# A change to a kernel

A Trainium2 kernel in raw Bass. Each change is traced through the code before it is run; then its result is given, and at the end why.

## The inputs

From the reference program:

~~~python
kernel_name = 'mk_flamingo_gated_d1_seqx_r8_3669c9'
~~~

The reference program's inputs, by name, type and shape:

~~~text
x: float32 [32, 128, 128]
ctx_1024: float32 [32, 120, 128]
mask_SxS2_ik0: int32 [128, 120]
g_xattn: float32 [1]
g_ffn: float32 [1]
L0_xattn_Wq: float32 [128, 128]
L0_xattn_bq: float32 [128]
L0_xattn_Wk: float32 [128, 128]
L0_xattn_bk: float32 [128]
L0_xattn_Wv: float32 [128, 128]
L0_xattn_bv: float32 [128]
L0_xattn_Wo: float32 [128, 128]
L0_xattn_bo: float32 [128]
L0_ffn_gate_w: float32 [128, 8]
L0_ffn_gate_b: float32 [8]
L0_ffn_w1: float32 [8, 128, 512]
L0_ffn_b1: float32 [8, 512]
L0_ffn_w2: float32 [8, 512, 128]
L0_ffn_b2: float32 [8, 128]
~~~

## The kernel

This version passes the check below. Parts that the changes do not touch are left out, as marked.

~~~python
from contextlib import ExitStack
import concourse.bass as bass
from concourse import mybir
F32 = mybir.dt.float32
F32R = mybir.dt.float32r
BF16 = mybir.dt.bfloat16
I32 = mybir.dt.int32
U32 = mybir.dt.uint32
ALU = mybir.AluOpType
ACT = mybir.ActivationFunctionType
AX_X = mybir.AxisListType.X
B, LQ, D = 32, 128, 128
LK = 120
NH, DK = 16, 8
NE, FF = 8, 512
NC = FF // 128
GB = 4
NG = B // GB
HG = 4
NHG = NH // HG
NP = GB * NHG
TOK = GB * LQ
KEYS = GB * LK
EPS = 1e-5
MASKED = -float(2 ** 100)
QUAD = 32
NR = GB * NG + 6
EXTRAS = {0: (("V", 0), ("C", 1)), 1: (("K", 1), ("PROJ", -1)),
          2: (("Z", 1), ("Q", 1)), 3: (("Z2", -1), ("GATE", -1))}
FIRST = ("C", "K", "Z", "Q", "V")
SB = (5, 1, 2)
NB = len(SB)
SB0 = [sum(SB[:b]) for b in range(NB)]
LAST = [SB0[b] + SB[b] for b in range(NB)]
TS = 256
TH = TS // 128
FULL = [(2 * n * TOK - NE * (TS - 1)) // TS for n in LAST[:-1]]
HS = 128
SINGLES = NE + 1
PAIRED = ((2 * NG * TOK + NE * (HS - 1)) // HS - SINGLES + 1) // 2
NTB = [n - b for n, b in zip(FULL + [PAIRED], [0] + FULL)] + [SINGLES]
UNIT = [TS] * NB + [HS]
NPH = len(NTB)
NTM = max(NTB)
CAP = NG * TOK
NJ = CAP // TS
ROWS = NE * CAP + NE * TS
W_B1 = FF + NC * D
W_B2 = W_B1 + NC
WROW = W_B2 + D
NW = 6
NZ = 6
ROUTE_1, ROUTE = 4, 17
R_COUNT = 10
R_POS = 13
NTAB = 12
ZW, Z_TOK, Z_EXP = D + 4, D, D + 1
NYO = 10
NDP = NYO + 6
TRASH = 2 + NDP * TS
UB = GB // 2
NU = B // UB
NYG = 6
NPT = 8
ZROW = 8 * ZW
NIT = 48
LEAD = TH + 1
OPENING = ((-2, (0, 1)), (-1, (2,)))
CA = NC // TH
PAIRS = 4
DRAIN_PAIRS = {32: 4, 33: 3, 34: 2, 35: 3, 36: 2, 37: 2}
NEVER = 10 ** 6
def tile_order():
    pairs = NTB[NB - 1]
    run = -(-pairs // ((SINGLES + 1) // 2))
    order, single = [(b, i) for b in range(NB - 1) for i in range(NTB[b])], 0
    for i in range(pairs):
        order.append((NB - 1, i))
        if i % run == run - 1:
            two = range(single, min(single + 2, SINGLES))
            order += [(NB, c) for c in two]
            single += len(two)
    return order + [(NB, c) for c in range(single, SINGLES)]
TILES = tile_order()
NT = len(TILES)
def halves(n):
    return UNIT[TILES[n][0]] // HS
HALF = [(n, r) for n in range(NT) for r in range(halves(n))]
NH2 = len(HALF)
HALF0 = [HALF.index((n, 0)) for n in range(NT)] + [NH2]
SUBS = 2 * (NH2 + TH)
def round_plan():
    subs, k, j = {}, B, 0
    while j < SUBS and k < NR:
        n = 2 * DRAIN_PAIRS.get(k, PAIRS)
        subs[k] = list(range(j, min(j + n, SUBS)))
        j, k = j + n, k + 1
    return subs
PLAN = round_plan()
OPEN = B - 1
ROUND_OF = {j: k for k, js in PLAN.items() for j in js}
PLANNED = len(ROUND_OF)
BEHIND = {1 + n: key for n, key in enumerate([(0, 4)] + [(1, part) for part in range(5)])}
BEHIND.update({PLANNED // 2 + n: key for n, key in enumerate([(2, part) for part in range(5)] + [(3, part) for part in range(4)])})
BESIDE = {n: (NG - 3, 4 + n) for n in range(GB)}
BESIDE.update({6 + n: (NG - 2, n) for n in range(2 * GB)})
BESIDE.update({16 + n: (NG - 1, n) for n in range(2 * GB)})
ROOT_AT = 6
FIRST_SUB = min(PLAN, default=B)
LAST_U = min(NHG * (FIRST_SUB - 1) + 1, NHG * B - 1)
STEPS = [o[0] for o in OPENING] + list(range(SUBS // 2))
STEP = {i: m for m, i in enumerate(STEPS)}
def rows_in(i):
    if i < 0:
        return dict(OPENING)[i]
    return (i + LEAD,) if i + LEAD < NH2 else ()
def rows_out(i):
    return i - TH if i >= TH else None
def chunks(i):
    n, r = HALF[i]
    each = NC // halves(n)
    return range(r * each, (r + 1) * each)
ZT_THROUGH = [sum(1 for i in STEPS[:m + 1] if rows_in(i)) for m in range(len(STEPS))]
YO_THROUGH = [sum(1 for i in STEPS[:m + 1] if rows_out(i) is not None) for m in range(len(STEPS))]
H_THROUGH = [sum(len(chunks(i)) for i in range(a + 1)) for a in range(NH2)]
def send_plan():
    plan, sent = {}, 0
    for i in range(NH2 + TH):
        most = (i % 4 == 1) if i in BESIDE else 1 if i <= max(BESIDE) else 1 + (i % 3 == 0)
        made = max(i - TH + 1, 0)
        n = made - sent if i == NH2 + TH - 1 else min(most, made - sent)
        plan[i] = list(range(sent + TH, sent + TH + n))
        sent += n
    return plan
SEND = send_plan()
STEP_OF_ROWS = {q: m for m, i in enumerate(STEPS) for q in rows_in(i)}
def late_u(a):
    return a % 2 == 0
def in_u(n):
    return n % 2 == 1 and n <= LAST_U
def prior_t(n):
    return max([m for m in range(max(n - 3, 0), n) if in_u(m) == in_u(n)], default=-1)
def entries_of(k):
    G, p = divmod(k, GB)
    found = []
    for one in EXTRAS[p]:
        F = G + one[1] if one else -1
        if one and (0 < F if one[0] in FIRST else 0 <= F) and F < NG:
            found.append((one[0], F))
        else:
            found.append(None)
    if p == 1 and not found[0] and 0 <= G - 2 < NG:
        found[0] = ("RANK", G - 2)
    return found
def riding(F):
    return ("RANK", F) not in ENTRY
def entry_order():
    order = [(name, 0) for name in FIRST]
    for k in range(NR):
        order += [key for key in entries_of(k) if key]
    return {key: n for n, key in enumerate(order)}
ENTRY = entry_order()
def rank_with(k):
    G, p = divmod(k + 1, GB)
    return G - 2 if p == 1 and 0 <= G - 2 < NG and riding(G - 2) else None
def at(group, per_group, k):
    return group * per_group + k
def wait(eng, sem, value):
    if value > 0:
        eng.wait_ge(sem, value)
def build(nc, x, ctx, mask, g_x, g_f, wq, bq, wk, bk, wv, bv, wo, bo, gate_w, gate_b, w1, b1, w2, b2,
          ident, sel, iota, hmask, out):
    with ExitStack() as es:
        def sb(name, shape, dt=F32):
            return es.enter_context(nc.sbuf_tensor(name, shape, dt))
        def ps(name):
            return es.enter_context(nc.psum_tensor(name, [128, 512], F32))
        def sem(name):
            return es.enter_context(nc.semaphore(name))
        zs = nc.dram_tensor("zs", [ROWS, ZW], F32, kind="Internal").ap()
        res = nc.dram_tensor("res", [TRASH + 2 * B * LQ, D], F32, kind="Internal").ap()
        wpk = nc.dram_tensor("wpk", [NE, 128, WROW], F32, kind="Internal").ap()
        b2d = nc.dram_tensor("b2d", [NE, D], F32, kind="Internal").ap()
        X = sb("X", [128, B, D])
        ctx_sb = sb("ctx_sb", [LK, B, D])
        I = sb("I", [128, 128])
        I_q = sb("I_q", [128, QUAD], BF16)
        iota_sb = sb("iota_sb", [128, NE])
        it_i = sb("it_i", [128, NIT], I32)
        it = sb("it", [128, NIT])
        tok_i = sb("tok_i", [128, B], I32)
        tokf = sb("tokf", [128, B])
        tri_i = sb("tri_i", [128, 128], I32)
        tri = sb("tri", [128, 128], F32R)
        zero = sb("zero", [128, ZROW])
        one_f = sb("one_f", [128, 128])
        jt = sb("jt", [128, NJ])
        odd8 = sb("odd8", [128, NE])
        ones = sb("ones", [128, 128], F32R)
        ebase = sb("ebase", [128, NE])
        upto = sb("upto", [128, NE, NE])
        hm = sb("hm", [128, HG])
        mb_q = sb("mb_q", [128, NHG, LK], BF16)
        mask_i = sb("mask_i", [128, NHG, LK], I32)
        mtmp = sb("mtmp", [128, 4])
        gx = sb("gx", [128, 1])
        gf = sb("gf", [128, 1])
        tx = sb("tx", [128, 1])
        tf = sb("tf", [128, 1])
        wq_sb = sb("wq_sb", [128, NHG, 32])
        wk_sb = sb("wk_sb", [128, NHG, 32])
        bq_raw = sb("bq_raw", [128, NHG])
        bk_raw = sb("bk_raw", [128, NHG])
        bqn = sb("bqn", [128, 1])
        bkn = sb("bkn", [128, 1])
        wv_sb = sb("wv_sb", [128, D])
        bv_sb = sb("bv_sb", [128, 1])
        bvb = sb("bvb", [128, 128])
        wo_sb = sb("wo_sb", [128, D])
        bo_sb = sb("bo_sb", [128, D])
        wg_sb = sb("wg_sb", [128, NE])
        bg_sb = sb("bg_sb", [128, NE])
        b2_sb = sb("b2_sb", [128, NE])
# ... lines 224 to 236 left out
        Q = sb("Q", [128, 2, TOK])
        Kb = sb("Kb", [128, 2, HG, KEYS])
        Kt = sb("Kt", [128, KEYS])
        Vm = sb("Vm", [LK, 2, GB * HG, NHG * (32 + DK)])
        oneV = sb("oneV", [LK, NHG, 32])
        nmax = sb("nmax", [128, 4, HG])
        P = sb("P", [128, 4, HG, LK])
        PT = sb("PT", [LK, NPT, HG * LQ])
        orec = sb("orec", [128, LQ])
        OT = sb("OT", [128, 2, TOK])
# ... lines 247 to 260 left out
        CU = sb("CU", [128, B + 1, NE], F32R)
# ... lines 262 to 285 left out
        H = sb("H", [128, 2, NC, TS])
# ... lines 287 to 292 left out
        spare = sb("spare", [128, 1])
        Sb = [ps(f"S{g}") for g in range(NHG)]
        Tb = ps("T")
        Eb = ps("E")
# ... lines 297 to 322 left out
        z1_done = sem("z1_done")
        max_done = sem("max_done")
        t_ready = sem("t_ready")
        pt_act = sem("pt_act")
# ... lines 327 to 359 left out
        N_FIRST = 16 * 5
        N_MASK = 16 * NHG * NHG
        N_CONST = 16 * 9
        N_WPK = 16 * (NE + 3)
        X_PARTS = ((GB, 2 * GB), (2 * GB, B))
        C_PARTS = ((0, GB), (GB, 2 * GB), (2 * GB, B))
        def group_x(G):
            return X[:, G * GB:(G + 1) * GB, :]
        def batch_x(G, i):
            return X[:, G * GB + i, :]
        def bank(*key):
            return Sb[ENTRY[key]] if ENTRY[key] < NHG else Eb
        def ranked(eng, F):
            if riding(F):
                eng.wait_ge(rank_read, sum(1 for f in range(F + 1) if riding(f)))
            else:
                freed(eng, "RANK", F)
        def ready(eng, *key):
            eng.wait_ge(e_ready, ENTRY[key] + 1)
        def freed(eng, *key):
            eng.wait_ge(e_free, ENTRY[key] + 1)
        def copied(eng, n):
            if n >= 0 and n % NHG >= 2:
                eng.wait_ge(pt_act, 2 * (n // NHG) + n % NHG - 1)
            elif n >= 0:
                eng.wait_ge(pt_dve, 2 * (n // NHG) + n % NHG + 1)
        def t_bank(n):
            return Ub if in_u(n) else Tb
        def u_bank(a):
            return Tb if late_u(a) else Ub
        def y_bank(m):
            return Sb[m % 2]
        def sent(r, n):
            return 16 * sum(halves(m) for m in range(r, n, NYO))
        def stored(eng):
            for r in range(NYO):
                wait(eng, y_out[r], sent(r, NT))
        def table_ready(eng, ph):
            eng.wait_ge(table_step, NTAB * (ph + 1))
        def zt_part(q):
            return zT[:, q // 2 % 2, q % 2 * HS:q % 2 * HS + HS]
        def h_part(q):
            return slice(q % 2 * HS, q % 2 * HS + HS)
        def unit_x(u):
            return X[:, u * UB:(u + 1) * UB, :]
        @block.sync
        def _(sp):
# ... lines 407 to 420 left out
            for dst, src in ((wo_sb[:], wo), (bv_sb[:], bv), (wg_sb[:], gate_w), (b2_sb[:], b2)):
                sp.dma_start(dst, src).then_inc(in_const, 16)
            for r, (b0, b1_) in enumerate(X_PARTS):
                sp.dma_start(X[:, b0:b1_, :], x[b0:b1_].rearrange("b q d -> q b d")).then_inc(in_x[r], 16)
                c0, c1 = C_PARTS[r + 1]
# ... lines 426 to 440 left out
            def load_w(n):
                ph, i = TILES[n]
                wait(sp, yo_done, HALF0[max(n - NW + 1, 0)])
                if i == 0:
                    table_ready(sp, ph)
                e = sp.value_load(tab[0:1, ph, 1, i:i + 1], min_val=0, max_val=NE - 1)
                sp.dma_start(wbuf[:, n % NW, :], wpk[bass.ds(e, 1)].squeeze(0)).then_inc(w_in[n % NW], 16)
            def load_z(n):
                ph, i = TILES[n]
                if i == 0:
                    table_ready(sp, ph)
                    for q in range(2):
                        sp.wait_ge(scat[q], 16 * 2 * GB * ((LAST[min(ph, NB - 1)] + 1 - q) // 2))
                if n >= NZ:
                    sp.wait_ge(zt_done, ZT_THROUGH[STEP_OF_ROWS[HALF0[n - NZ + 1] - 1]])
                row = sp.value_load(tab[0:1, ph, 0, i:i + 1], min_val=0, max_val=ROWS - UNIT[ph])
                sp.dma_start(zin[:, n % NZ, 0:halves(n), :], zs[bass.ds(row, UNIT[ph])].rearrange("(h p) d -> p h d", p=128)
                             ).then_inc(z_in[n % NZ], 16)
            def load_results(u):
                if u >= NYG:
                    sp.wait_ge(comb_done, u - NYG + 1)
                sp.dma_start(yg[:, u % NYG, :, :, :].rearrange("p i k d -> p (i k) d"),
                             res[TRASH:].rearrange("(p c) d -> p c d", p=LQ)[:, 2 * UB * u:2 * UB * (u + 1), :]
                             ).then_inc(yg_in[u % NYG], 16)
            def result(u):
                sp.wait_ge(comb_done, u + 1)
                sp.dma_start(out[u * UB:(u + 1) * UB].rearrange("b q d -> q b d"), unit_x(u)).then_inc(out_done, 16)
            sp.wait_ge(wpk_done, N_WPK)
            w_next = z_next = 0
            for n in range(NT):
                ahead = FULL[-1] if ROUND_OF.get(2 * HALF0[n + 1] - 1, NEVER) <= GB * (NG + 1) + 1 else NT
                while z_next < min(n + NZ, ahead) or w_next < min(n + NW, ahead):
                    if z_next < min(n + NZ, ahead):
# ... lines 474 to 487 left out
        def _(pe):
            mm = nc.tensor.matmul
            def entry(*key):
                if ENTRY[key] >= len(FIRST):
                    pe.wait_ge(e_free, ENTRY[key])
                return bank(*key)
            def z_entry(G):
                a = entry("Z", G)
                pe.wait_ge(z1_done, G + 1)
                for i in range(GB):
                    last = nc.tensor.transpose(a[:, i * LQ:(i + 1) * LQ], z1[:, i, :], I[:])
                last.then_inc(e_ready, 1)
            def c_entry(G):
                a = entry("C", G)
                pe.wait_ge(in_ctx[min(G, 2)], 16)
                for i in range(GB):
                    last = nc.tensor.transpose(a[:, i * LK:(i + 1) * LK], ctx_sb[:, G * GB + i, :], I[0:LK, 0:LK])
                last.then_inc(e_ready, 1)
            def k_entry(G):
                a = entry("K", G)
                freed(pe, "C", G)
                mm(a[:, 0:KEYS], wk_sb[:].rearrange("p g r -> p (g r)"), cT[:], start=True, stop=True).then_inc(e_ready, 1)
            def q_entry(G):
                a = entry("Q", G)
                freed(pe, "Z", G)
                mm(a[:], wq_sb[:].rearrange("p g r -> p (g r)"), z1T[:], start=True, stop=True).then_inc(e_ready, 1)
            def v_entry(G):
                a = entry("V", G)
                freed(pe, "C", G)
                for i in range(GB):
                    last = mm(a[0:LK, i * D:(i + 1) * D], cT[:, i * LK:(i + 1) * LK], wv_sb[:], start=True, stop=True)
                last.then_inc(e_ready, 1)
            def add_masks(k):
                if k == 0:
                    for name in FIRST[0:NHG]:
                        freed(pe, name, 0)
                else:
                    pe.wait_ge(s_free, NHG * k)
                for g in range(NHG):
                    for r in range(NHG):
                        rows, c = slice(QUAD * r, QUAD * r + QUAD), QUAD * ((r + g) % NHG)
                        mm(Sb[g][c:c + QUAD, 0:HG * LK].rearrange("p (j k) -> p j k", j=HG), I_q[rows, :],
                           mb_q[rows, g, :].unsqueeze(1).broadcast_to((QUAD, HG, LK)), start=True, stop=False,
                           tile_position=(QUAD * r, c))
            def scores(k):
                G, i = divmod(k, GB)
                if i == 0:
                    freed(pe, "Q", G)
                    pe.wait_ge(kb_done, G + 1)
                    pe.wait_ge(kb_first, 1)
                for g in range(NHG):
                    r = slice(32 * g, 32 * g + 32)
                    mm(Sb[g][:, 0:HG * LK].rearrange("p (j k) -> p j k", j=HG), Q[r, G % 2, i * LQ:(i + 1) * LQ],
                       Kb[r, G % 2, :, i * LK:(i + 1) * LK], start=False, stop=True,
                       tile_position=(32 * g, 0)).then_inc(s_ready, 1)
            def transposes(n):
                pe.wait_ge(s_free, n + 1)
                copied(pe, prior_t(n))
                for j in range(HG):
                    last = nc.tensor.transpose(t_bank(n)[0:LK, j * LQ:(j + 1) * LQ], P[:, n % 4, j, :], I[:])
                last.then_inc(t_ready, 1)
            def values(k):
                G, i = divmod(k, GB)
                copied(pe, NHG * k + 1)
                copied(pe, NHG * k + NHG - 1)
                if i == 0:
                    freed(pe, "V", G)
                pe.wait_ge(o_free, k + 1)
                for g in range(NHG):
                    for j in range(HG):
                        mm(Ob[32 * j:32 * j + 32, 0:LQ], Vm[:, G % 2, i * HG + j, 32 * g:32 * g + 32],
                           PT[:, (NHG * k + g) % NPT, j * LQ:(j + 1) * LQ],
                           start=(g == 0), stop=(g == NHG - 1), tile_position=(0, 32 * j))
            def sums(k):
                for g in range(NHG):
                    for j in range(HG):
                        last = mm(Ob[32 * j:32 * j + 32, LQ:2 * LQ], oneV[:, g, :],
                                  PT[:, (NHG * k + g) % NPT, j * LQ:(j + 1) * LQ],
                                  start=(g == 0), stop=(g == NHG - 1), tile_position=(0, 32 * j))
                F = rank_with(k)
                if F is not None:
                    last = ranks(F, Ob[:, 2 * LQ:512])
                last.then_inc(pv_done, 1)
            def proj_entry(G):
                a = entry("PROJ", G)
                pe.wait_ge(o_free, at(G, GB, GB) + 1)
                for i in range(GB):
                    last = mm(a[:, i * D:(i + 1) * D], OT[:, G % 2, i * LQ:(i + 1) * LQ], wo_sb[:], start=True, stop=True)
                last.then_inc(e_ready, 1)
            def z2_entry(F):
                a = entry("Z2", F)
                pe.wait_ge(z2_done, F + 1)
                for i in range(GB):
                    last = nc.tensor.transpose(a[:, i * LQ:(i + 1) * LQ], z2[:, F % 2, i, 0:D], I[:])
                last.then_inc(e_ready, 1)
            def gate_entry(F):
                a = entry("GATE", F)
                freed(pe, "Z2", F)
                for i in range(GB):
                    last = mm(a[:, i * NE:(i + 1) * NE], z2T[:, i * LQ:(i + 1) * LQ], wg_sb[:], start=True, stop=True)
                last.then_inc(e_ready, 1)
            def ranks(F, a):
                c0 = F * GB
                pe.wait_ge(route_step, at(F, ROUTE, R_COUNT))
                mm(a[:, 0:GB * NE], tri[:], Mh[:].rearrange("p i e -> p (i e)"), start=True, stop=False)
                last = mm(a[:, 0:GB * NE], ones[:], CU[:, c0:c0 + GB, :].rearrange("p i e -> p (i e)"), start=False,
                          stop=True)
                if F + 1 in LAST:
                    last = mm(a[:, GB * NE:(GB + 1) * NE], ones[:], CU[:, c0 + GB, :], start=True, stop=True)
                return last
            def rank_entry(F):
                a = entry("RANK", F)
                ranks(F, a).then_inc(e_ready, 1)
            entries = {"Z": z_entry, "C": c_entry, "K": k_entry, "Q": q_entry, "V": v_entry, "PROJ": proj_entry,
                       "Z2": z2_entry, "GATE": gate_entry, "RANK": rank_entry}
            def first_product(a):
                n, r = HALF[a]
                pe.wait_ge(w_in[n % NW], 16 * (n // NW + 1))
                pe.wait_ge(zt_done, ZT_THROUGH[STEP_OF_ROWS[HALF0[n + 1] - 1]])
                if a >= 2:
                    pe.wait_ge(h_done, H_THROUGH[a - 2])
                elif late_u(a):
                    copied(pe, NHG * B - 1)
                else:
                    copied(pe, LAST_U)
                rows = zT[:, a // 2 % 2, :] if halves(n) == TH else zt_part(a)
                w = halves(n) * HS
                for c, h in enumerate(chunks(a)):
                    last = mm(u_bank(a)[:, c * w:(c + 1) * w], wbuf[:, n % NW, h * 128:(h + 1) * 128],
                              rows, start=True, stop=True)
                last.then_inc(u_ready, 1)
            def y_step(i):
                m = STEP[i]
                y = y_bank(m)
                if m >= 2:
                    wait(pe, yo_done, YO_THROUGH[m - 2])
                    wait(pe, zt_done, ZT_THROUGH[m - 2])
                else:
                    pe.wait_ge(s_free, NHG * (B - 1) + m + 1)
                q = rows_out(i)
                if q is not None:
                    n = HALF[q][0]
                    pe.wait_ge(h_done, H_THROUGH[HALF0[n + 1] - 1])
                    for c in range(NC):
                        last = mm(y[:, 2 * 128:3 * 128], H[:, q // 2 % 2, c, h_part(q)],
                                  wbuf[:, n % NW, FF + c * D:FF + (c + 1) * D], start=(c == 0), stop=(c == NC - 1))
                for q in rows_in(i):
                    n, h = HALF[q]
                    c0 = 3 if i != OPENING[0][0] else 2 + q % 2
                    pe.wait_ge(z_in[n % NZ], 16 * (n // NZ + 1))
                    last = nc.tensor.transpose(y[:, c0 * 128:(c0 + 1) * 128], zin[:, n % NZ, h, 0:D], I[:])
                last.then_inc(y_ready, 1)
            def pair(keys):
                for j in keys:
                    i, q = divmod(j, 2)
                    if q == 1:
                        y_step(i)
                    elif i < NH2:
                        first_product(i)
            def round_(k):
                ks = PLAN.get(k, [])
                old, new = 0 <= k - 1 < B, k + 1 < B
                first, second = entries_of(k)
                if first:
                    entries[first[0]](first[1])
                if old:
                    values(k - 1)
                    sums(k - 1)
                for g in range(NHG):
                    pair(ks[2 * g:2 * g + 2])
                    if k < B:
                        transposes(NHG * k + g)
                    if g == 1 and second:
                        entries[second[0]](second[1])
                if k == 0:
                    pe.wait_ge(prep_dve, 15)
                    pe.wait_ge(b2t_done, 1)
                    mm(Ob[:, 0:D], bvb[:], wo_sb[:], start=True, stop=True).then_inc(bvo_ready, 1)
                if new:
                    add_masks(k + 1)
                    scores(k + 1)
                if k == OPEN:
                    for i, _ in OPENING:
                        y_step(i)
            pe.wait_ge(in_id, 16)
            c_entry(0)
            pe.wait_ge(in_first, N_FIRST)
            k_entry(0)
            z_entry(0)
            q_entry(0)
            pe.wait_ge(prep_dve, 4)
            add_masks(0)
            scores(0)
            pe.wait_ge(in_wv, 16)
            v_entry(0)
            pe.wait_ge(in_const, N_CONST)
            nc.tensor.transpose(Ob[0:NE, D:2 * D], b2_sb[:], I[:]).then_inc(b2p_ready, 1)
            for k in range(NR):
                round_(k)
            pair(range(PLANNED, SUBS))
        @block.scalar
        def _(act):
            def exps(n):
                act.wait_ge(max_done, n + 1)
                wait(act, t_ready, n - 3)
                a = Sb[n % NHG]
                for j in range(HG):
                    ins = nc.scalar.activation(P[:, n % 4, j, :], a[:, j * LK:(j + 1) * LK], ACT.Exp,
                                               bias=nmax[:, n % 4, j:j + 1])
                ins.then_inc(s_free, 1)
            def copy_pt(n):
                act.wait_ge(t_ready, n + 1)
                wait(act, pv_done, n // NHG - 1)
                nc.scalar.copy(PT[:, n % NPT, :], t_bank(n)[0:LK, :]).then_inc(pt_act, 1)
            def evict(name, G):
                key = (name, G)
                a = bank(*key)
                if name == "Z":
                    ready(act, *key)
                    nc.scalar.copy(z1T[:], a[:]).then_inc(e_free, 1)
                elif name == "V":
                    ready(act, *key)
                    if G == 0:
                        act.wait_ge(const_done, 3)
                    nc.scalar.copy(Vm[:, G % 2, :, :].rearrange("p b (g c) -> p (b g) c", g=NHG)[:, :, 0:DK],
                                   a[0:LK, :].rearrange("p (h d) -> p h d", d=DK)).then_inc(e_free, 1)
                elif name == "C":
                    ready(act, *key)
                    nc.scalar.copy(cT[:], a[:, 0:KEYS]).then_inc(e_free, 1)
                elif name == "K":
                    ready(act, *key)
                    wait(act, kb_done, G)
                    nc.scalar.activation(Kt[:], a[:, 0:KEYS], ACT.Identity, bias=bkn[:, 0:1]).then_inc(e_free, 1)
                elif name == "Z2":
                    ready(act, *key)
                    nc.scalar.copy(z2T[:], a[:]).then_inc(e_free, 1)
                elif name == "Q":
                    ready(act, *key)
                    nc.scalar.activation(Q[:, G % 2, :], a[:], ACT.Identity, bias=bqn[:, 0:1]).then_inc(e_free, 1)
            def hidden(a):
                n = HALF[a][0]
                act.wait_ge(u_ready, a + 1)
                q = (HALF0[n + 1] - 1 if halves(n) == TH else a) - 2 * TH
                if q >= 0:
                    act.wait_ge(y_ready, STEP[q + TH] + 1)
                w = halves(n) * HS
                for c, h in enumerate(chunks(a)):
                    half = H[:, a // 2 % 2, h, :] if halves(n) == TH else H[:, a // 2 % 2, h, h_part(a)]
                    nc.scalar.activation(half, u_bank(a)[:, c * w:(c + 1) * w], ACT.Relu,
                                         bias=wbuf[:, n % NW, W_B1 + h:W_B1 + h + 1]).then_inc(h_done, 1)
            def pair(keys):
                for j in keys:
                    if j % 2 == 0 and j // 2 < NH2:
                        hidden(j // 2)
            def round_(k):
                ks = PLAN.get(k, [])
                G, p = divmod(k, GB)
                first, second = entries_of(k)
                if k < B:
                    exps(NHG * k)
                pair(ks[0:1])
                if k < B:
                    exps(NHG * k + 1)
                if first:
                    evict(*first)
                if k == 0:
                    evict("V", 0)
                    act.wait_ge(in_const, N_CONST)
                    nc.scalar.activation(tx[:], gx[:], ACT.Tanh).then_inc(tanh_done, 1)
                    nc.scalar.activation(tf[:], gf[:], ACT.Tanh).then_inc(tanh_done, 1)
                    act.wait_ge(b2p_ready, 1)
                    nc.scalar.copy(b2t[:], Ob[0:NE, D:2 * D]).then_inc(b2t_done, 1)
                if k < B:
# ... lines 761 to 770 left out
                pair(ks[6:7])
                if p == 0 and 0 <= G - 2 < NG:
                    act.wait_ge(route_step, at(G - 2, ROUTE, ROUTE_1))
                    nc.scalar.activation(ediff[:], diff[:], ACT.Exp).then_inc(ediff_done, 1)
            evict("C", 0)
            act.wait_ge(prep_dve, 3)
            evict("K", 0)
            evict("Z", 0)
# ... lines 779 to 782 left out
            for u in range(NU):
                act.wait_ge(yg_in[u % NYG], 16 * (u // NYG + 1))
                for i in range(u * UB, (u + 1) * UB):
                    G, r = divmod(i, GB)
# ... lines 787 to 790 left out
        def _(pool):
            def rstd(mv, r, done, G):
                nc.gpsimd.tensor_tensor(r[:, 0, :], mv[:, :, 1], eps4[:], ALU.add).then_inc(done, 1)
                pool.wait_ge(done, at(G, 2, 1))
                nc.gpsimd.tensor_tensor(r[:, 1, :], r[:, 0, :], mhalf4[:], ALU.pow).then_inc(done, 1)
            def normalise(dst, G, mv, r, done, r_done, batches=range(GB)):
                pool.wait_ge(r_done, at(G, 2, 2))
                for i in batches:
                    ins = nc.gpsimd.tensor_scalar(dst[:, i, :], batch_x(G, i), mv[:, i, 0:1], r[:, 1, i:i + 1],
                                                  ALU.subtract, ALU.mult)
                if batches[-1] == GB - 1:
                    ins.then_inc(done, 1)
            def masked_keys(G, heads):
                if heads[0] == 0:
                    freed(pool, "K", G)
                    if G >= 2:
                        pool.wait_ge(s_ready, NP * (G - 1))
                for j in heads:
                    ins = nc.gpsimd.tensor_scalar(Kb[:, G % 2, j, :], Kt[:], hm[:, j:j + 1], None, ALU.mult)
                if heads[-1] == HG - 1:
                    ins.then_inc(kb_done, 1)
            def residual_base(G):
                if G >= 1:
                    freed(pool, "PROJ", G - 1)
                nc.gpsimd.tensor_tensor(xb[:], group_x(G), bo_sb[:].unsqueeze(1).broadcast_to((128, GB, D)),
                                        ALU.add).then_inc(xb_done, 1)
            def behind_sums(k):
                if 1 <= k <= B:
                    pool.wait_ge(pv_done, k)
# ... lines 820 to 832 left out
            def scatter_out(i):
                q = rows_out(i)
                if q is None:
                    return
                n, h = HALF[q]
                pool.wait_ge(yo_done, q + 1)
                nc.gpsimd.indirect_dma_start(
                    out=res, out_offset=bass.IndirectOffsetOnAxis(ap=dpos[:, n % NDP, h:h + 1], axis=0),
                    in_=yo[:, n % NYO, h, :], in_offset=None).then_inc(y_out[n % NYO], 16)
            def half(F, n):
                if 0 <= F < NG - 1:
                    scatter(F, n, 2 * GB)
            def drain(i):
                pool.wait_ge(y_ready, STEP[i] + 1)
                if i in BESIDE:
                    F, n = BESIDE[i]
                    scatter(F, n, 2 * GB)
                if i == ROOT_AT:
                    pool.wait_ge(ln2_step, at(NG - 1, 2, 2))
                    rstd(mv2[:], rstd2[:], rstd2_done, NG - 1)
                for n in SEND[i]:
                    scatter_out(n)
            def queries(G, batches):
                if 2 <= G < NG:
                    normalise(z1, G, mv1[:, G], rstd1[:, G], z1_done, rstd1_done, batches)
            def keys(G, j):
                if G < NG:
                    masked_keys(G, (j,))
            def rows(F):
                if 0 <= F < NG:
                    pool.wait_ge(ln2_step, at(F, 2, 2))
                    rstd(mv2[:], rstd2[:], rstd2_done, F)
                    if F >= 2:
                        pool.wait_ge(scat[F % 2], 16 * 2 * GB * (F // 2))
                    normalise(z2[:, F % 2, :, 0:D], F, mv2[:], rstd2[:], z2_done, rstd2_done)
            def round_(k):
                G, p = divmod(k, GB)
                if p == 0 and k < B:
                    if G >= 1:
                        ready(pool, "Z", G)
# ... lines 873 to 878 left out
                    half(G - 3, 4)
                elif p == 1 and k < B:
                    behind_sums(k)
                    half(G - 3, 5)
# ... lines 883 to 885 left out
                    half(G - 3, 7)
                elif p == 2 and k < B:
                    rows(G - 1)
                    keys(G + 1, 2)
                elif p == 3 and k < B:
                    keys(G + 1, 3)
                    behind_sums(k)
                    half(G - 2, 0)
                    residual_base(G)
                    half(G - 2, 1)
                    if G + 2 < NG:
                        pool.wait_ge(ln1_step, at(G + 2, 2, 2))
                        rstd(mv1[:, G + 2], rstd1[:, G + 2], rstd1_done, G + 2)
                else:
                    if k == B:
                        behind_sums(k)
                        for n in range(2, GB):
                            half(G - 3, n)
            nc.gpsimd.memset(eps4[:], EPS)
            nc.gpsimd.memset(mhalf4[:], -0.5)
            nc.gpsimd.iota(it_i[:], pattern=[[1, NIT]], base=0, channel_multiplier=0).then_inc(prep_pool, 1)
            nc.gpsimd.iota(tri_i[:], pattern=[[1, 128]], base=0, channel_multiplier=-1).then_inc(prep_pool, 1)
            nc.gpsimd.iota(tok_i[:], pattern=[[2, B]], base=TRASH, channel_multiplier=2 * B)
            nc.gpsimd.iota(own_i[:], pattern=[[128, NDP * TH]], base=2, channel_multiplier=1).then_inc(prep_pool, 1)
            nc.gpsimd.memset(zero[:], 0.0).then_inc(prep_pool, 1)
            nc.gpsimd.memset(CU[:, 0, :].bitcast(F32), 0.0)
            nc.gpsimd.memset(z2[:, :, :, D:ZW], 0.0)
            nc.gpsimd.memset(oneV[:], 0.0).then_inc(const_done, 1)
            pool.wait_ge(const_done, 1)
            for g in range(NHG):
                nc.gpsimd.memset(oneV[:, g, DK * g:DK * g + DK], 1.0)
            pool.wait_ge(ln1_step, at(0, 2, 2))
            rstd(mv1[:, 0], rstd1[:, 0], rstd1_done, 0)
            nc.gpsimd.memset(Vm[:, 0, :, :], 0.0).then_inc(const_done, 1)
            freed(pool, "K", 0)
            nc.gpsimd.tensor_scalar(Kb[:, 0, 0, :], Kt[:], hm[:, 0:1], None, ALU.mult).then_inc(kb_done, 1)
            nc.gpsimd.memset(Vm[:, 1, :, :], 0.0).then_inc(const_done, 1)
            pool.wait_ge(ln1_step, at(1, 2, 2))
            rstd(mv1[:, 1], rstd1[:, 1], rstd1_done, 1)
            ready(pool, "Z", 0)
            normalise(z1, 1, mv1[:, 1], rstd1[:, 1], z1_done, rstd1_done)
            pool.wait_ge(prep_dve, 15)
            pool.wait_ge(o_free, 1)
            for k in range(B + 1):
                round_(k)
            for i in range(NH2 + TH):
                drain(i)
        @block.vector
        def _(dve):
            v = nc.vector
            def apart():
                v.memset(spare[0:1, :], 0.0)
            def stats(stat, mv, G, step):
                wait(dve, step, at(G, 2, 0))
                for i in range(GB):
                    ins = v.bn_stats(stat[:, i, :], batch_x(G, i))
                ins.then_inc(step, 1)
                dve.wait_ge(step, at(G, 2, 1))
                apart()
                for i in range(GB):
                    ins = v.bn_aggr(mv[:, i, :], stat[:, i, :])
                ins.then_inc(step, 1)
            def row_max(n):
                dve.wait_ge(s_ready, n + 1)
                if n >= 4:
                    dve.wait_ge(s_free, n - 3)
                v.tensor_reduce(nmax[:, n % 4, :], Sb[n % NHG][:, 0:HG * LK].rearrange("p (j k) -> p j k", j=HG),
                                AX_X, ALU.max, negate=True).then_inc(max_done, 1)
            def copy_pt(n):
                dve.wait_ge(t_ready, n + 1)
                wait(dve, pv_done, n // NHG - 1)
                v.tensor_copy(PT[:, n % NPT, :], t_bank(n)[0:LK, :]).then_inc(pt_dve, 1)
            def slots(F, a):
                ins = v.tensor_tensor(pe8[:], a[:, 0:GB * NE].rearrange("p (i e) -> p i e", i=GB),
                                      ebase[:].unsqueeze(1).broadcast_to((128, GB, NE)), ALU.add)
                if F + 1 in LAST:
                    ins = v.tensor_scalar(tot[:], a[:, GB * NE:(GB + 1) * NE],
                                          float(-HS if F + 1 == NG else 1 - TS), None, ALU.add)
                return ins
            def unload(k):
                dve.wait_ge(pv_done, k + 1)
                G, i = divmod(k, GB)
                v.reciprocal(orec[:], Ob[:, LQ:2 * LQ]).then_inc(orec_done, 1)
                F = rank_with(k)
                if F is not None:
                    slots(F, Ob[:, 2 * LQ:512]).then_inc(rank_read, 1)
                dve.wait_ge(orec_done, k + 1)
                if i == 0 and G >= 2:
                    ready(dve, "PROJ", G - 2)
                v.tensor_tensor(OT[:, G % 2, i * LQ:(i + 1) * LQ], Ob[:, 0:LQ], orec[:], ALU.mult).then_inc(o_free, 1)
            def residual(G):
                ready(dve, "PROJ", G)
                dve.wait_ge(xb_done, G + 1)
                v.tensor_tensor(group_x(G), bank("PROJ", G)[:].rearrange("p (i d) -> p i d", i=GB), xb[:],
                                ALU.add).then_inc(e_free, 1)
            def route(F, part):
                count = [(0, 0, ROUTE_1, R_COUNT, R_COUNT, R_POS)[part]]
                def then(ins, needed=True):
                    count[0] += 1
                    ins.then_inc(route_step, 1)
                    if needed:
                        dve.wait_ge(route_step, at(F, ROUTE, count[0]))
                if part == 0:
                    ready(dve, "GATE", F)
                    v.tensor_tensor(gs[:], bank("GATE", F)[:, 0:GB * NE].rearrange("p (i e) -> p i e", i=GB),
                                    bg_sb[:].unsqueeze(1).broadcast_to((128, GB, NE)),
                                    ALU.add).then_inc(e_free, 1)
                elif part == 1:
                    freed(dve, "GATE", F)
                    apart()
                    for i in range(GB):
                        ins = v.max(top[:, i, :], gs[:, i, :])
                    then(ins)
                    apart()
                    for i in range(GB):
                        ins = v.max_index(idx[:, i, :], top[:, i, :], gs[:, i, :])
                    then(ins)
                    then(v.tensor_tensor(diff[:], top[:, :, 1], top[:, :, 0], ALU.subtract), False)
                    then(v.tensor_copy(idxf[:], idx[:, :, 0:2]))
                    assert count[0] == ROUTE_1
                elif part == 2:
                    dve.wait_ge(route_step, at(F, ROUTE, ROUTE_1))
                    c0 = F * GB
                    for k in range(2):
                        ins = v.tensor_tensor(hot[:, F, k, :, :], iota_sb[:].unsqueeze(1).broadcast_to((128, GB, NE)),
                                              idxf[:, :, k].unsqueeze(2).broadcast_to((128, GB, NE)), ALU.is_equal)
                    then(ins)
                    then(v.tensor_tensor(Mh[:], hot[:, F, 0, :, :], hot[:, F, 1, :, :], ALU.add))
# ... lines 1014 to 1020 left out
                elif part == 4:
                    ranked(dve, F)
                    then(v.tensor_tensor(pm[:], hot[:, F, :, :, :], pe8[:].unsqueeze(1).broadcast_to((128, 2, GB, NE)), ALU.mult))
                    then(v.tensor_reduce(posf[:, F, :, :], pm[:], AX_X, ALU.add))
                    dve.wait_ge(z2_done, F + 1)
                    v.tensor_copy(z2[:, F % 2, :, Z_TOK], tokf[:, F * GB:(F + 1) * GB])
                    v.tensor_copy(z2[:, F % 2, :, Z_EXP], idxf[:, :, 0])
                    then(v.tensor_copy(posu[:, F, :, :], posf[:, F, :, :]), False)
                    assert count[0] == R_POS
                else:
                    dve.wait_ge(ediff_done, F + 1)
                    then(v.tensor_scalar(esum[:], ediff[:], 1.0, None, ALU.add))
# ... lines 1033 to 1036 left out
            def table(b, part):
                nt = NTB[b]
                count = [(0, 1, 5, 9, NTAB)[part]]
                def then(ins, needed=True):
                    count[0] += 1
                    ins.then_inc(table_step, 1)
                    if needed:
                        dve.wait_ge(table_step, NTAB * b + count[0])
                if part == 0:
                    if b < NB:
# ... lines 1047 to 1050 left out
                        dve.wait_ge(tot_read, b + 1)
                        then(v.tensor_reduce(all8[:], tcmp[:], AX_X, ALU.add))
                    else:
                        v.scalar_tensor_tensor(odd8[:], all8[:], float(TS), tot[:], ALU.mult, ALU.subtract).then_inc(tot_read, 1)
                        dve.wait_ge(tot_read, NB + 1)
# ... lines 1056 to 1058 left out
                elif part == 1:
                    then(v.tensor_tensor(nt8[:], all8[:], used[:, 0:NE], ALU.subtract), False)
                    then(v.tensor_tensor(g8[:], all8[:], used[:, 1:NE + 1], ALU.subtract))
                    then(v.tensor_tensor(tend[:], upto[:], nt8[:].unsqueeze(1).broadcast_to((128, NE, NE)), ALU.mult))
                    then(v.tensor_reduce(end8[:], tend[:], AX_X, ALU.add))
                    assert count[0] == 5
                elif part == 2:
                    then(v.tensor_tensor(icmp[:, 0:nt, :], end8[:].unsqueeze(1).broadcast_to((128, nt, NE)),
                                         it[:, 0:nt].unsqueeze(2).broadcast_to((128, nt, NE)), ALU.is_le))
                    then(v.tensor_tensor(imul[:, 0:nt, :], icmp[:, 0:nt, :], g8[:].unsqueeze(1).broadcast_to((128, nt, NE)),
                                         ALU.mult), False)
                    then(v.tensor_reduce(exf[:, b, 0:nt], icmp[:, 0:nt, :], AX_X, ALU.add))
                    then(v.tensor_reduce(stf[:, 0:nt], imul[:, 0:nt, :], AX_X, ALU.add))
                    assert count[0] == 9
                elif part == 3:
# ... lines 1074 to 1079 left out
                    assert count[0] == NTAB
                else:
                    def kept(ins, n):
                        ins.then_inc(used_step, 1)
                        dve.wait_ge(used_step, 5 * b + n)
                    kept(v.tensor_tensor(st8[:], end8[:], nt8[:], ALU.subtract), 1)
                    kept(v.tensor_scalar(left8[:], st8[:], -1.0, float(nt), ALU.mult, ALU.add), 2)
                    kept(v.scalar_tensor_tensor(left8[:], left8[:], 0.0, nt8[:], ALU.max, ALU.min), 3)
                    kept(v.tensor_tensor(used[:, 0:NE], used[:, 0:NE], left8[:], ALU.add), 4)
                    if b < NB - 1:
                        kept(v.tensor_scalar(first[:, b + 1:b + 2], used[:, 0:1], 1.0, None, ALU.add), 5)
                    else:
                        kept(v.tensor_scalar(used[:, 0:NE], used[:, 0:NE], float(TH), None, ALU.mult), 5)
                        kept(v.tensor_scalar(first[:, NB:NB + 1], used[:, 0:1], float(TH), None, ALU.add), 6)
            def y_step(i):
                m = STEP[i]
                y = y_bank(m)
                dve.wait_ge(y_ready, m + 1)
                rows = rows_in(i)
                if rows:
                    n, h = HALF[rows[-1]]
                    hs = halves(n)
                    if rows[0] == HALF0[n]:
                        b, c = TILES[n]
                        v.scalar_tensor_tensor(dsum[:, n % NDP, 0:hs], zin[:, n % NZ, 0:hs, Z_EXP], exf[:, b, c:c + 1],
                                               zin[:, n % NZ, 0:hs, Z_TOK], ALU.not_equal, ALU.add).then_inc(dsum_done, 1)
                    if h == hs - 1:
                        dve.wait_ge(dsum_done, n + 1)
                        v.tensor_tensor(dpos[:, n % NDP, 0:hs], dsum[:, n % NDP, 0:hs], own[:, n % NDP, 0:hs], ALU.max)
                    if rows[0] >= 2 * TH:
                        dve.wait_ge(u_ready, HALF0[HALF[rows[-1] - 2 * TH][0] + 1])
                    if len(rows) == 2:
                        ins = v.tensor_copy(zT[:, rows[0] // 2 % 2, :], y[:, 2 * 128:4 * 128])
                    else:
                        ins = v.tensor_copy(zt_part(rows[0]), y[:, 3 * 128:4 * 128])
                    ins.then_inc(zt_done, 1)
                q = rows_out(i)
                if q is not None:
                    n, h = HALF[q]
                    wait(dve, y_out[n % NYO], sent(n % NYO, n))
                    v.tensor_tensor(yo[:, n % NYO, h, :], y[:, 2 * 128:3 * 128], wbuf[:, n % NW, W_B2:WROW],
                                    ALU.add).then_inc(yo_done, 1)
            def step(keys):
                for j in keys:
                    if j % 2:
                        y_step(j // 2)
                        if j // 2 in BEHIND:
                            table(*BEHIND[j // 2])
            def combine(u):
                for i in range(u * UB, (u + 1) * UB):
                    G, r = divmod(i, GB)
                    dve.wait_ge(yg_in[u % NYG], 16 * (u // NYG + 1))
                    v.scalar_tensor_tensor(batch_x(G, r), yg[:, u % NYG, i % UB, 0, :], pw[:, G, 0, r:r + 1], batch_x(G, r),
                                           ALU.mult, ALU.add).then_inc(comb_first, 1)
                dve.wait_ge(comb_first, UB * (u + 1))
                dve.wait_ge(weighed, u + 1)
                v.tensor_tensor(unit_x(u), unit_x(u), yg[:, u % NYG, :, 1, :], ALU.add).then_inc(comb_done, 1)
            done = [0]
            def made(ins, needed=True):
                done[0] += 1
                ins.then_inc(prep_dve, 1)
                if needed:
                    dve.wait_ge(prep_dve, done[0])
            def round_(k):
# ... lines 1144 to 1149 left out
                if k == 0:
# ... lines 1151 to 1154 left out
                    made(v.tensor_scalar(bvb[:], one_f[:], bv_sb[:, 0:1], None, ALU.mult), False)
                if first and first[0] in taken:
                    taken[first[0]](first[1])
                if 0 <= k - 1 < B:
# ... lines 1159 to 1175 left out
                step(ks[3:4])
                if second and second[0] in taken:
                    taken[second[0]](second[1])
                if p == 0 and 0 <= G - 2 < NG:
                    route(G - 2, 2)
                if p == 1 and 0 <= G - 2 < NG and G >= NG - 1:
                    route(G - 2, 4)
                if p == 1 and G - 2 == NG - 1:
                    route(G - 2, 5)
                step(ks[5:6])
                step(ks[7:8])
                if p == 1 and 0 <= G - 1 < NG:
                    freed(dve, "PROJ", G - 1)
                    apart()
                    stats(stat2, mv2[:], G - 1, ln2_step)
                if p == 2 and 0 <= G - 2 < NG:
                    if G < NG - 1:
                        route(G - 2, 4)
                    route(G - 2, 5)
                if G - 1 == LAST[0] and p == 2:
                    table(0, 0)
                    table(0, 1)
                if G - 1 == LAST[0] and p == 3:
                    table(0, 2)
                if G - 2 == LAST[0] and p == 0:
                    table(0, 3)
                if k + 2 < NG:
                    if k == 0:
                        dve.wait_ge(in_x[1], 16)
                    stats(stat1, mv1[:, k + 2], k + 2, ln1_step)
                if p == 3 and 0 <= G - 1 < NG:
                    route(G - 1, 1)
                if k == OPEN:
# ... lines 1209 to 1216 left out
            for g in range(NHG):
                r = slice(QUAD * g, QUAD * g + QUAD)
                ins = v.tensor_copy(I_q[r, :], I[r, r])
            made(ins, False)
            dve.wait_ge(in_first, N_FIRST)
            made(v.tensor_scalar(wq_sb[:], wq_sb[:], isq, None, ALU.mult), False)
            for g in range(NHG):
                r = slice(32 * g, 32 * g + 32)
                v.tensor_scalar(bqn[r, :], bq_raw[r, g:g + 1], isq, None, ALU.mult)
                ins = v.tensor_copy(bkn[r, :], bk_raw[r, g:g + 1])
# ... lines 1227 to 1233 left out
            freed(dve, "K", 0)
            for j in range(1, HG):
                ins = v.tensor_scalar(Kb[:, 0, j, :], Kt[:], hm[:, j:j + 1], None, ALU.mult)
            ins.then_inc(kb_first, 1)
            made(v.tensor_reduce(mtmp[:, 0:1], mb_q[:, 0, :], AX_X, ALU.max))
            made(v.tensor_scalar(mtmp[:, 1:2], mtmp[:, 0:1], 0.0, None, ALU.is_equal))
            made(v.reciprocal(mtmp[:, 2:3], mtmp[:, 1:2]))
# ... lines 1241 to 1260 left out
def kernel(x, ctx_1024, mask_SxS2_ik0, g_xattn, g_ffn, L0_xattn_Wq, L0_xattn_bq, L0_xattn_Wk, L0_xattn_bk,
# ... lines 1262 to 1268 left out
    def stacked(w):
        return np.ascontiguousarray(np.transpose(np.asarray(w)[rows], (2, 0, 1)))
    def stacked_bias(b):
        return np.ascontiguousarray(np.asarray(b)[rows].T)
    sel = np.zeros((2 * NE, NE, 128), np.float32)
    sel[np.arange(NE), np.arange(NE)] = 1
    sel[NE + np.arange(NE), np.arange(NE)] = 1
    hmask = (r[:, None] // 8 % 4 == np.arange(HG)[None, :]).astype(np.float32)
    c = np.ascontiguousarray
    a = np.asarray
# ... lines 1279 to 1292 left out
    for name, v in arrays.items():
        named[f"in_{name}"] = v
        args.append(nc.dram_tensor(f"in_{name}", v.shape, mybir.dt.from_np(v.dtype), kind="ExternalInput").ap())
    out = nc.dram_tensor("out_0", (B, LQ, D), F32, kind="ExternalOutput").ap()
# ... lines 1297 to 1300 left out
~~~

## The check

Each version is built for the chip and then run in the instruction-level simulator with its race detector on. The run must end, and the outputs must be finite and agree with the reference within bounds. A version can fail by a data race, a semaphore race, a deadlock, NaN or inf, wrong values, a read of memory that it has not written, or a refusal by the build. The simulator fills memory that was never written with NaN and refuses most reads of bytes that still belong to an earlier tile.

## Change 1, to the kernel above

~~~diff
--- before.py
+++ after.py
@@ -160,6 +160,9 @@
         order += [key for key in entries_of(k) if key]
     return {key: n for n, key in enumerate(order)}
 ENTRY = entry_order()
+def max_parts(n):
+    return (slice(0, 2), slice(2, HG)) if n % NHG == 0 else (slice(0, HG),)
+MAXES = [sum(len(max_parts(m)) for m in range(n)) for n in range(NHG * B)]
 def rank_with(k):
     G, p = divmod(k + 1, GB)
     return G - 2 if p == 1 and 0 <= G - 2 < NG and riding(G - 2) else None
@@ -688,10 +691,12 @@
         @block.scalar
         def _(act):
             def exps(n):
-                act.wait_ge(max_done, n + 1)
                 wait(act, t_ready, n - 3)
                 a = Sb[n % NHG]
                 for j in range(HG):
+                    for h, heads in enumerate(max_parts(n)):
+                        if j == heads.start:
+                            act.wait_ge(max_done, MAXES[n] + h + 1)
                     ins = nc.scalar.activation(P[:, n % 4, j, :], a[:, j * LK:(j + 1) * LK], ACT.Exp,
                                                bias=nmax[:, n % 4, j:j + 1])
                 ins.then_inc(s_free, 1)
@@ -949,8 +954,10 @@
                 dve.wait_ge(s_ready, n + 1)
                 if n >= 4:
                     dve.wait_ge(s_free, n - 3)
-                v.tensor_reduce(nmax[:, n % 4, :], Sb[n % NHG][:, 0:HG * LK].rearrange("p (j k) -> p j k", j=HG),
-                                AX_X, ALU.max, negate=True).then_inc(max_done, 1)
+                for h, heads in enumerate(max_parts(n)):
+                    v.tensor_reduce(nmax[:, n % 4, heads],
+                                    Sb[n % NHG][:, heads.start * LK:heads.stop * LK].rearrange("p (j k) -> p j k", k=LK),
+                                    AX_X, ALU.max, negate=True).then_inc(max_done, 1)
             def copy_pt(n):
                 dve.wait_ge(t_ready, n + 1)
                 wait(dve, pv_done, n // NHG - 1)
~~~

### Trace

1. The diff, hunk by hunk.
   - Module level: adds `max_parts(n)`, which gives `slice(0,2), slice(2,4)` when `n % NHG == 0` and otherwise `slice(0,4)`. It also adds `MAXES[n]`, the number of parts before tile n.
   - `exps` on ScalarE: the single `act.wait_ge(max_done, n + 1)` goes. The wait `max_done >= MAXES[n] + h + 1` now stands before the head at which each part starts. Touches `max_done`, `Sb[n % 4]`, `nmax[:, n % 4, j]`, `P[:, n % 4, j]`.
   - `row_max` on VectorE: one `tensor_reduce` becomes one per part, each with `.then_inc(max_done, 1)`. Touches `nmax[:, n % 4, heads]` and columns `heads.start*LK` to `heads.stop*LK` of `Sb[n % 4]`.

2. New names. `NHG`, `HG` and `B` are defined above the insertion point: NHG = 16/4 = 4, HG = 4, B = 32. `MAXES` has 128 entries: 0, 2, 3, 4, 5, 7, 8, 9, 10, ... A group of four tiles makes 5 increments, so `MAXES[64]` = 80 and `MAXES[127]` = 31*5 + 4 = 159. `exps` is called with n from 0 to 127, so no index runs out.

3. Do the increments meet the waits?
   - n = 0: VectorE raises `max_done` to 1 and then 2. ScalarE waits for 1 before j = 0 and for 2 before j = 2.
   - n = 1: one part, raising to 3; the wait is 2 + 0 + 1 = 3.
   - n = 64: parts raise to 81 and 82; the waits are 81 and 82.
   - n = 127: raises to 160; the wait is 160.
   All printed increments come from one engine, whose queue is strict FIFO, so value 1 cannot come from the second part. The counting closes.

4. Shapes and operand rules. For part 1 of n = 0 the input is `Sb[0][:, 240:480]`, rearranged with k = 120 into [128, 2, 120]. The output is `nmax[:, 0, 2:4]`, [128, 2], and the reduction is along X. Part 0 takes columns 0 to 239. For n = 1 the slice is 0:480, as before. The start, 240 fp32, is byte 960, aligned and inside the 2 KiB bank. VectorE may read PSUM, with a single PSUM input here. No new buffer is allocated.

5. Is `nmax` read before it is written? For n = 0, heads 0 and 1 read `nmax[:, 0, 0:1]` and `[1:2]`, written by part 0 and covered by `max_done >= 1`. Heads 2 and 3 read elements written by part 1 and covered by `max_done >= 2`. Part 1's write may overlap the reads of heads 0 and 1, but the bytes differ (elements 2 and 3 against 0 and 1), and SBUF carries no bank rule between these engines here. Slot reuse stands under `dve.wait_ge(s_free, n - 3)`: for n = 4 that is `s_free >= 1`, given by the last exp of tile 0. Both parts follow that wait.

6. Does the moved wait make a cycle? In `exps`, `wait(act, t_ready, n - 3)` is now taken first. For n = 4 it asks `t_ready >= 1`, which is `transposes(0)`, needing `s_free >= 1` from exps of tile 0. `row_max` depends on `s_ready` and `s_free`, neither of which depends on the order of these two waits inside the same ScalarE stream. Both were required before the first exp in the old code as well. No deadlock comes from this.

7. Is PE kept away from the bank? `add_masks(k)` waits `s_free >= NHG * k`, raised only after the last exp of each tile. That exp comes after the wait for the last part, so PE does not write `Sb[0]` during either part.

8. Are the two readers of `Sb[n % NHG]` kept apart? In the old code ScalarE's first read came after `max_done >= n + 1`, raised when the only reduce of tile n had completed. VectorE was therefore out of the bank before ScalarE entered it. For n = 0 now:
   - VectorE issues part 0 (reads `Sb[0][:, 0:240]`, raises to 1), then part 1 (reads `Sb[0][:, 240:480]`, raises to 2). No wait stands between them.
   - ScalarE passes `wait_ge(max_done, 1)` and reads `a[:, 0:120]` for j = 0, then `a[:, 120:240]` for j = 1. Only before j = 2 does it wait for 2.
   So part 1's read and the exps of heads 0 and 1 have no order in either direction. `Sb[0]` is one [128, 512] fp32 tensor, 2 KiB per partition, one bank, and both engines cover all 128 partitions, so all four quadrants meet.

9. Does it matter that both sides only read, and disjoint columns? The Trainium skill's page "PSUM — Partial Sum Buffer" says it does. Any two different engines among TensorE, ScalarE and VectorE on one bank and quadrant at once raise the collision error, ScalarE read against VectorE read included, disjoint columns included. Colliding reads also mostly return wrong data. Its rule is to guard by bank and quadrant, not by address. Disjoint columns do not close the suspicion.

10. Could another wait order the two by accident? ScalarE's `t_ready >= n - 3` concerns tile n - 4 and says nothing of part 1 of tile n. For n = 0 it is skipped, since the value is negative. VectorE waits only on `s_ready` and on `s_free >= n - 3` before part 0. Nothing printed separates part 1 from exps 0 and 1. Timing points the same way: part 1 is 240 fp32 elements at 1x, roughly 250 ns plus its fixed cost, and ScalarE is released exactly as part 1 begins. The same overlap recurs at n = 4, 8, ..., 124, always in `Sb[0]`; middle trip n = 64 has waits 81 and 82 with the same gap. Tiles with n % 4 != 0 keep the full order.

11. Left-out lines: parts of `round_` on ScalarE and VectorE are not printed, so the exact place of `row_max` calls among others is unseen. No wait in those places could enter between the two reduces inside `row_max`, or between the wait and the first exp in `exps`, because both bodies are printed whole.

12. Weighing. Counts, shapes, slot reuse, PE exclusion and wait order all close. One fault remains: VectorE's second reduce and ScalarE's first two exps read one PSUM bank with nothing between them, from the very first tile. If the detector treats read against read in a bank as harmless, the values would be right and the version would pass; that is the residual doubt. The forecast is a PSUM bank conflict at n = 0 on `Sb[0]`, met before any output is compared.

Verdict before the run: it fails with a data race (chance of passing: 25 in 100).

### Result

The version failed with a data race.

~~~text
PsumBankConflict: PSUM bank conflict (core 0): Activation READ(S0) and the earlier DVE READ(S0) both use PSUM bank 0, partitions 0-31, and nothing orders them: the earlier instruction is DVE instruction #47 and engine Activation is only synchronized with DVE instructions through #46.
Prior Instruction I-7710 : DVE TensorReduce out=[dt.float32@nmax_set+2:[[16, 128], [1, 2]]] in=[dt.float32@S0_set+240:[[512, 128], [120, 2], [1, 120]]] op=AluOpType.max axis=AxisListType.X negate=True  update:S[max_done]++1
Current Instruction I-5371 : ACT Activation wait:S[max_done]>=1 out=[dt.float32@P_set:[[1920, 128], [1, 120]]] in=[dt.float32@S0_set:[[512, 128], [1, 120]], dt.float32@nmax_set:[[16, 128], [1, 1]], 1, 0] func=ActivationFunctionType.Exp 
~~~

## Why change 1 failed

Another version passed the same check. Against the failing version:

~~~diff
--- before.py
+++ after.py
@@ -160,9 +160,6 @@
         order += [key for key in entries_of(k) if key]
     return {key: n for n, key in enumerate(order)}
 ENTRY = entry_order()
-def max_parts(n):
-    return (slice(0, 2), slice(2, HG)) if n % NHG == 0 else (slice(0, HG),)
-MAXES = [sum(len(max_parts(m)) for m in range(n)) for n in range(NHG * B)]
 def rank_with(k):
     G, p = divmod(k + 1, GB)
     return G - 2 if p == 1 and 0 <= G - 2 < NG and riding(G - 2) else None
@@ -658,6 +655,9 @@
                     sums(k - 1)
                 for g in range(NHG):
                     pair(ks[2 * g:2 * g + 2])
+                    if new and g == NHG - 1:
+                        add_masks(k + 1)
+                        scores(k + 1)
                     if k < B:
                         transposes(NHG * k + g)
                     if g == 1 and second:
@@ -666,9 +666,6 @@
                     pe.wait_ge(prep_dve, 15)
                     pe.wait_ge(b2t_done, 1)
                     mm(Ob[:, 0:D], bvb[:], wo_sb[:], start=True, stop=True).then_inc(bvo_ready, 1)
-                if new:
-                    add_masks(k + 1)
-                    scores(k + 1)
                 if k == OPEN:
                     for i, _ in OPENING:
                         y_step(i)
@@ -691,12 +688,10 @@
         @block.scalar
         def _(act):
             def exps(n):
+                act.wait_ge(max_done, n + 1)
                 wait(act, t_ready, n - 3)
                 a = Sb[n % NHG]
                 for j in range(HG):
-                    for h, heads in enumerate(max_parts(n)):
-                        if j == heads.start:
-                            act.wait_ge(max_done, MAXES[n] + h + 1)
                     ins = nc.scalar.activation(P[:, n % 4, j, :], a[:, j * LK:(j + 1) * LK], ACT.Exp,
                                                bias=nmax[:, n % 4, j:j + 1])
                 ins.then_inc(s_free, 1)
@@ -954,10 +949,8 @@
                 dve.wait_ge(s_ready, n + 1)
                 if n >= 4:
                     dve.wait_ge(s_free, n - 3)
-                for h, heads in enumerate(max_parts(n)):
-                    v.tensor_reduce(nmax[:, n % 4, heads],
-                                    Sb[n % NHG][:, heads.start * LK:heads.stop * LK].rearrange("p (j k) -> p j k", k=LK),
-                                    AX_X, ALU.max, negate=True).then_inc(max_done, 1)
+                v.tensor_reduce(nmax[:, n % 4, :], Sb[n % NHG][:, 0:HG * LK].rearrange("p (j k) -> p j k", j=HG),
+                                AX_X, ALU.max, negate=True).then_inc(max_done, 1)
             def copy_pt(n):
                 dve.wait_ge(t_ready, n + 1)
                 wait(dve, pv_done, n // NHG - 1)
~~~

The change splits the reduce of each tile with `n % NHG == 0` into two VectorE instructions, each with `.then_inc(max_done, 1)`. In `exps` ScalarE waits for `MAXES[n] + h + 1` only where a part starts.

For n = 0 those waits are 1 before head 0 and 2 before head 2. When the first reduce completes, `max_done` is 1 and the exp of head 0 may read `Sb[0][:, 0:120]`. The second reduce, I-7710, reads `Sb[0][:, 240:480]`, and its own increment to 2 has not been waited for.

The message names that pair: I-5371 waits `S[max_done]>=1`, is synchronized through DVE #46, and the reduce is #47. `S0` is [128, 512] fp32, one 2 KiB bank, so disjoint columns do not help. The rule, from both the message and the Trainium skill's PSUM page, is to order engines by bank and quadrant, reads against reads included.

The repair restores one reduce over `0:HG * LK` and `act.wait_ge(max_done, n + 1)` before the first exp. ScalarE then enters the bank after VectorE's only reduce of that tile, a cure and not a silencing. The passing version also moves `add_masks(k + 1)` and `scores(k + 1)` ahead of the round's last `transposes`; that TensorE move puts no wait between a reduce and an exp, so it does not bear on this fault.

The skill page measured this read-read pairing on trn2 as raising `PSUM_COLLISION`, with readers mostly getting wrong data. An overlap on a chip would be harmful; this kernel on a chip was not run.

The trace in hindsight. The forecast was right, and by the real cause. Step 8 decided it: it set the second reduce beside the exps of heads 0 and 1, with nothing between them. Step 9 then refused disjoint columns and read-only access as a defence.

One step is false in a detail. Step 7 says "`add_masks(k)` waits `s_free >= NHG * k`"; at k = 0 the code instead calls `freed(pe, name, 0)` for four entries, and the conclusion holds.

Recounted and correct: `MAXES[64]` = 64 + 16 = 80, `MAXES[127]` = 127 + 32 = 159, final `max_done` 160, column 240 at byte 960.

The result settles the doubt of step 12: the checker does object to two reads. Step 11 met left-out lines but did not rest on them.

To carry over. When one PSUM read is split into parts so that another engine can start on the first part, check whether all parts lie in one bank and quadrant. If they do, the other engine's reads must be ordered against every part, for instance by a wait for the last part, even when both only read and their columns are disjoint.
